# A change to a kernel

A Trainium2 kernel in raw Bass. Each change is traced through the code before it is run; then its result is given, and at the end why.

## The inputs

From the reference program:

~~~python
kernel_name = 'mk_adj_preln_d4_adj_r2_88bc3b'
~~~

The reference program's inputs, by name, type and shape:

~~~text
x: float32 [1354, 512]
adj: float32 [1354, 1354]
L1_gnn_adj_scaling_factor: float32 []
L1_gnn_weight: float32 [512, 512]
L1_gnn_wgt_alpha: float32 []
L1_gnn_act_alpha: float32 []
L1_gnn_act_alpha2: float32 []
L2_gnn_W1: float32 [512, 64]
L2_gnn_W2: float32 [64, 64]
L2_gnn_W3: float32 [512, 64]
L2_gnn_U1_0: float32 [512, 512]
L2_gnn_U1_1: float32 [512, 512]
L2_gnn_U2_0: float32 [512, 512]
L2_gnn_U2_1: float32 [512, 512]
L2_gnn_gamma: float32 [512]
L2_gnn_beta: float32 [512]
L3_gnn_W: float32 [8, 512, 64]
L3_gnn_a1: float32 [8, 64]
L3_gnn_a2: float32 [8, 64]
L3_gnn_W1: float32 [256, 512]
L3_gnn_b1: float32 [256]
L3_gnn_W2: float32 [128, 256]
L3_gnn_b2: float32 [128]
L3_gnn_W3: float32 [256, 128]
L3_gnn_b3: float32 [256]
L3_gnn_W4: float32 [512, 256]
L3_gnn_b4: float32 [512]
~~~

## The kernel

This version passes the check below. Parts that the changes do not touch are left out, as marked.

~~~python
import concourse.bass as bass
from concourse import mybir
F32 = mybir.dt.float32
BF16 = mybir.dt.bfloat16
ALU = mybir.AluOpType
ACT = mybir.ActivationFunctionType
AX_X = mybir.AxisListType.X
N, D, P = 1354, 512, 128
NT = -(-N // P)
NP = NT * P
DC = D // P
HEADS, HD, ATTN = 8, 64, 64
CHUNKS = [(0, 512), (512, 1024), (1024, N)]
MAGIC = 1.5 * 2.0 ** 23
ACT_LEVELS = 15.0
WGT_LEVELS = 7.0
LEAD_ROWS = ((range(0, 2), range(9, NT)),) * 2
OWN_ROWS = range(2, 9)
FIRST_PICK = 16
# ... lines 20 to 31 stand in the diff
        sup_done sup_a sup_b sup_c q_ready q_staged logits nmax exp_done pt_turned pt_copied
        att_done ln_stats ln_affine ln_tile pads_ready h3_ready h3_turned h3_copied g0_done g1_done qk_done
        g0_kept g1_kept xa_ready xa_turned xa_copied xu_done xu_kept g2_done qk2_done qk2_kept
        search_e search_s own_mid ctl lead_mid verdict lead_moved tally act_sum rk_ready g2_kept
        z_added qk_kept u_in x_spilled pick0 pick1 pick2 pick3 keep_ready gam_in beta_in x_beta
        y_ready y_a x3_ready x_back h4_ready h4_turned h4_copied wh_done wh_kept wh_prod scores_kept
        ed_turned ed_row wcat_in mask_done rows_out db0_in db1_in dmax_step dmax_kept ab_ready
        ab_turned ab_rows ab_out ab0_in ab1_in wh_staged low_ready t_ready t_own p_exp t_masked
        t_masked_own p_used h0_ready h1_ready head_kept inverses ev_b ev_c ev_exp enc_ready mlp_in
        o1_done o1_kept o2_done o2_kept o3_done o3_kept y4_done out_a out_ready out_stored
    """.split()
    S = {n: nc.alloc_semaphore(n) for n in sem_names}
    stage = {i: nc.alloc_semaphore(f"stage{i}_ended") for i in (7, 8, 9, 10)}
    WORDS = 53208
    arena = nc.alloc_sbuf_tensor("arena", [P, WORDS], F32)
    at = [0]
    def region(words):
        at[0] += words
        assert at[0] <= WORDS, at[0]
        return at[0] - words
    def view(off, words):
# ... lines 53 to 56 left out
    F = [nodes(o) for o in oF]
# ... lines 58 to 84 left out
    (deg, dinv, rsum, rinv, lna, lnb, rad, root, nmax, Zs, tau, lo, hi, Fm, mid, ge, kept, rk) = cols
# ... lines 86 to 91 left out
    bound, signs, base = deg, rsum, rad
# ... lines 93 to 103 left out
    stats = view(oQS, 6 * NT).rearrange("p (t s) -> p t s", s=6)
# ... lines 105 to 108 left out
    mean_var = view(oQS + 80, 2 * NT).rearrange("p (t j) -> p t j", j=2)
# ... lines 110 to 154 left out
    def tiles(body, after_two=None):
        def run(e):
            body(0, 0, 0)
            body(1, 1, 0)
            if after_two:
                after_two()
            with e.Fori(1, NT // 2) as p:
                body(2 * p, 0, p)
                body(2 * p + 1, 1, p)
            body(NT - 1, 0, NT // 2)
# ... lines 165 to 175 left out
    def col(c, t):
        return c[:, bass.ds(t, 1)]
# ... lines 178 to 187 left out
    G2_KEPT = [8, 13, 18, 23, 28, 33, 38, 42, 47, 52, 57]
    TURN_LATER = (1,)
    P_ADDED = ([8, 9, 10, 11, 11, 12, 13, 14, 15], [2, 3, 4, 6, 7, 9, 11, 12, 14, 15])
    PAIR = 2
    TRIALS = ROUNDS * PAIR
    MOVES = TRIALS - PAIR
    block = nc.Block()
    with block:
        @block.sync
        def _(e):
            def at_block(t, b):
                e.dma_start(ST[b], ins["adjT_blocks"][bass.ds(t, 1), :, :].rearrange("o p n -> (o p) n")).then_inc(S[f"at{b}_in"], 16)
            def split_block(t):
                if t >= 2:
                    e.wait_ge(S["a_rest"], t - 1)
                e.dma_start(PT[t % 2], ins["adjT_blocks"][t:t + 1, :, :].rearrange("o p n -> (o p) n")).then_inc(S[f"row{t % 2}_in"], 16)
            def load_at_blocks(used, first=0):
                for t in range(first, NT):
                    two_back(e, S[used], t)
                    at_block(t, t % 2)
# ... lines 208 to 216 stand in the diff
                e.dma_start(ST[b], ins["adj_rows"][t * P:(t + 1) * P, :]).then_inc(S[f"row{b}_in"], 16)
                e.dma_start(PT[b], ins["adjT_rows"][t * P:(t + 1) * P, :]).then_inc(S[f"row{b}_in"], 16)
            e.dma_start(scal[:, 0:5], ins["scalars"]).then_inc(S["scal_in"], 16)
            e.dma_start(w_raw.rearrange("p (c d) -> p c d", d=D), ins["L1_gnn_weight"].rearrange("(c p) d -> p c d", p=P)).then_inc(S["w_in"], 16)
            e.wait_ge(S["deg_done"], NT)
            e.wait_ge(S["rsum_done"], NT)
            for t in range(NT):
                two_back(e, S["p1_product"], t)
                at_block(t, t % 2)
                if t == 1:
                    split_block(0)
                    split_block(1)
                if t in BLOCKS_AT:
                    split_block(2 + BLOCKS_AT.index(t))
            e.wait_ge(S["q_a"], 1)
            e.dma_start(U[:, 0], ins["L2_gnn_U1_0"].rearrange("(c p) d -> p c d", p=P)).then_inc(S["u_in"], 16)
            e.dma_start(U[:, 1], ins["L2_gnn_U1_1"].rearrange("(c p) d -> p c d", p=P)).then_inc(S["u_in"], 16)
            e.wait_ge(S["p1_product"], NT)
            at_block(0, 0)
            at_block(1, 1)
# ... lines 237 to 243 left out
            e.dma_start(U[:, 0], ins["L2_gnn_U2_0"].rearrange("(c p) d -> p c d", p=P)).then_inc(S["u_in"], 16)
            e.dma_start(U[:, 1], ins["L2_gnn_U2_1"].rearrange("(c p) d -> p c d", p=P)).then_inc(S["u_in"], 16)
# ... lines 246 to 249 left out
            e.dma_start(gamma_b, ins["gamma_b"]).then_inc(S["gam_in"], 16)
            e.dma_start(beta_b, ins["beta_b"]).then_inc(S["beta_in"], 16)
            e.dma_start(F[1], spill.rearrange("(t p) d -> p t d", p=P)).then_inc(S["x_back"], 16)
            e.dma_start(Wcat, ins["Wcat"].rearrange("(c p) m -> p c m", p=P)).then_inc(S["wcat_in"], 16)
            e.dma_start(a1b, ins["a1_b"]).then_inc(S["wcat_in"], 16)
            e.dma_start(a2b, ins["a2_b"]).then_inc(S["wcat_in"], 16)
            end_stage(e, 7)
            def mask_rows(t, b, p):
                two_back(e, S["mask_done"], t)
                e.dma_start(ST[b], ins["adj_rows"][bass.ds(t * P, P), :]).then_inc(S[f"row{b}_in"], 16)
                e.dma_start(PT[b], ins["adjT_rows"][bass.ds(t * P, P), :]).then_inc(S[f"row{b}_in"], 16)
# ... lines 261 to 264 left out
            for b in range(2):
                e.dma_start(DB[b], rows_dram[b:b + 1, 0:N].to_broadcast([P, N])).then_inc(S[f"db{b}_in"], 16)
            with e.Fori(1, HEADS // 2) as p:
                for b in range(2):
                    e.wait_ge(S["dmax_kept"], 2 * p + b - 1)
                    e.dma_start(DB[b], rows_dram[bass.ds(2 * p + b, 1), 0:N].to_broadcast([P, N])).then_inc(S[f"db{b}_in"], 16)
# ... lines 271 to 273 left out
            def load_ab(h, b):
                for i in range(2):
                    e.dma_start(AB[b][i], rows_dram[bass.ds(h + 8 + 8 * i, 1), 0:N].to_broadcast([P, N])).then_inc(S[f"ab{b}_in"], 16)
# ... lines 277 to 283 left out
            e.dma_start(m1, ins["M1"].rearrange("(c p) m -> p c m", p=P)).then_inc(S["mlp_in"], 16)
            e.dma_start(m2, ins["M2"].rearrange("(c p) m -> p c m", p=P)).then_inc(S["mlp_in"], 16)
            e.dma_start(m3, ins["M3"]).then_inc(S["mlp_in"], 16)
            e.dma_start(m4, ins["M4"].rearrange("(c p) m -> p c m", p=P)).then_inc(S["mlp_in"], 16)
            e.dma_start(b4b, ins["b4_b"]).then_inc(S["mlp_in"], 16)
            e.dma_start(bcols[:, 0:5], ins["bcols"]).then_inc(S["mlp_in"], 16)
# ... lines 290 to 297 left out
        def _(e):
            e.memset(ident, 0.0).then_inc(S["const_id0"], 1)
            e.memset(identb, 0.0).then_inc(S["const_id0"], 1)
            e.memset(ones, 1.0).then_inc(S["const_id0"], 1)
            e.wait_ge(S["const_id0"], 3)
            e.affine_select(out=ident, in_=ident, compare_op=ALU.not_equal, fill=1.0, base=0,
                            pattern=[[-1, P]], channel_multiplier=1).then_inc(S["const_ready"], 1)
            e.affine_select(out=identb, in_=identb, compare_op=ALU.not_equal, fill=1.0, base=0,
                            pattern=[[-1, P]], channel_multiplier=1).then_inc(S["const_ready"], 1)
            e.wait_ge(S["ln_tile"], 2 * NT)
# ... lines 308 to 315 left out
            for s in range(2):
                e.wait_ge(S["exp_done"], NT * (s + 1))
                for g, rows in enumerate(LEAD_ROWS[s]):
# ... lines 319 to 322 left out
                    for j in range(TRIALS):
                        c = slice(rows[j % PAIR], rows[j % PAIR] + 1)
                        n = TRIALS * (2 * s + g) + j
                        e.wait_ge(S["act_sum"], 2 * n + 1)
                        step(e.tensor_scalar(ge[:, c], signs[:, c], float(N), mid[:, c], ALU.add, ALU.mult))
                        e.tensor_scalar(Fm[:, c], ge[:, c], 0.5, tau[:, c], ALU.mult, ALU.add).then_inc(S["tally"], 1)
            e.wait_ge(S["beta_in"], 16)
            e.wait_ge(S["x_back"], 16)
            for t in range(NT):
                e.tensor_tensor(out=F[1][:, t, :], in0=F[1][:, t, :], in1=beta_b, op=ALU.add).then_inc(S["x_beta"], 1)
            for i in (7, 8, 9, 10):
                end_stage(e, i)
            e.memset(encT[:, :, N:NP], 0.0)
            for h in range(HEADS):
                for i, k in enumerate(BY_POOL):
                    e.wait_ge(S["t_ready"], h * len(BY_POOL) + (i + 1))
                    e.tensor_tensor(out=TP[k % 4], in0=TP[k % 4], in1=maskT[:, k, 0:N], op=ALU.add).then_inc(S["t_masked"], 1)
        @block.scalar
        def _(e):
            roots = [0]
            def root_of(width_, first=0):
                roots[0] += 1
                e.wait_ge(S["sqrt_in"], roots[0])
# ... lines 346 to 366 stand in the diff
                two_back(e, S["sup_done"], t)
                e.activation(XIT[t % 2], bank(2 + t % 2, 256).bitcast(BF16), ACT.Copy).then_inc(S["xi_copied"], 1)
            def split_high(t):
                e.wait_ge(S[f"row{t % 2}_in"], ROWS_IN[t % 2] + 16 * (t // 2 + 1))
                if t >= 3:
                    e.wait_ge(S["p2_product"], t - 2)
                e.activation(A_PARTS[0][t % 3], PT[t % 2], ACT.Copy).then_inc(S["a_high"], 1)
            def split_mid(t):
                e.wait_ge(S["a_rest"], t + 1)
                e.activation(A_PARTS[1][t % 3], a_left, ACT.Copy).then_inc(S["a_mid"], 1)
            def relu_of(t, done):
                e.activation(F[1][:, t, :], F[0][:, t, :], ACT.Relu, scale=col(lna, t), bias=col(lnb, t)).then_inc(S[done], 1)
            for t in range(NT):
                if t:
                    copy_xi(t - 1)
                root_of(1, t)
                if t in SPLIT_AT:
                    split_high(SPLIT_AT.index(t))
                e.wait_ge(S["ln_tile"], t + 1)
                relu_of(t, "h1_ready")
# ... lines 387 to 395 left out
            for t in range(NT):
                if t + 3 < NT:
                    split_high(t + 3)
                root_of(1, t)
                if t + 3 < NT:
                    split_mid(t + 3)
                e.wait_ge(S["ln_tile"], NT + t + 1)
# ... lines 403 to 414 left out
            def softmax(s):
                def body(t, b, p):
                    if not isinstance(t, int) or t < NT - 1:
                        stage_q(s, t + 1, 1 - b)
                    e.wait_ge(S["nmax"], NT * s + t + 1)
                    e.activation(E[:, t, :], ps[:, b * 1536:b * 1536 + N], ACT.Exp, bias=col(nmax, t), accum_out=col(Zs, t)).then_inc(S["exp_done"], 1)
                return body
            def above(s, g, j):
# ... lines 423 to 430 left out
                e.activation(ACT_SCRATCH[0], E[:, t, :], ACT.Sign, bias=mid[:, t:t + 1],
                             accum_out=signs[:, t:t + 1]).then_inc(S["act_sum"], 1)
            def excess(s, g, j):
# ... lines 434 to 437 left out
                e.activation(ACT_SCRATCH[1], E[:, t, :], ACT.Relu, bias=mid[:, t:t + 1],
                             accum_out=bound[:, t:t + 1]).then_inc(S["act_sum"], 1)
            def judge(s, g, j):
# ... lines 441 to 444 left out
                e.activation(ge[:, t:t + 1], bound[:, t:t + 1], ACT.Sign, scale=-1.0, bias=Fm[:, t:t + 1]).then_inc(S["verdict"], 1)
            def move(s, g, j):
                t = LEAD_ROWS[s][g][j % PAIR]
                e.wait_ge(S["verdict"], TRIALS * (2 * s + g) + j + 1)
                e.activation(mid[:, t:t + 1], ge[:, t:t + 1], ACT.Identity, scale=width(j // PAIR + 1),
                             bias=mid[:, t:t + 1]).then_inc(S["lead_moved"], 1)
# ... lines 451 to 468 left out
            def scaled(t):
# ... lines 470 to 473 left out
                e.activation(XA[t % 2], bank(6 + t % 2), ACT.Identity, scale=rk[:, t:t + 1]).then_inc(S["xa_ready"], 1)
# ... lines 475 to 513 left out
                        keep_g2(t)
                if slot in TURNED[1]:
                    turned(1, TURNED[1].index(slot))
            stage_q(0, 0, 0)
            tiles(softmax(0))(e)
            lead(0, 0, visit_first)
            lead(0, 1, visit_first)
            for t in range(len(SCALED), NT):
                xa_turned(t - 1)
                scores(t - 1)
                if t < NT - 1:
                    turned(0, t + 1)
                scaled(t)
            xa_turned(NT - 1)
            scores(NT - 1)
            e.wait_ge(S["qk2_kept"], NT)
            stage_q(1, 0, 0)
            tiles(softmax(1))(e)
            lead(1, 0, visit_second)
            lead(1, 1, visit_second)
            for t in range(len(TURNED[1]), NT):
# ... lines 535 to 548 stand in the diff
            def keep_wh(t, b, p):
                e.wait_ge(S["h4_turned"], t + 1)
                two_back(e, S["wh_done"], t)
                e.activation(HT[b], bank(2 + b), ACT.Copy).then_inc(S["h4_copied"], 1)
                if not isinstance(t, int) or t < NT - 1:
                    h4(t + 1, 1 - b)
                e.wait_ge(S["wh_done"], t + 1)
                e.activation(Wh[:, t, :], bank(b), ACT.Copy).then_inc(S["wh_kept"], 1)
            h4(0, 0)
            tiles(keep_wh)(e)
            e.wait_ge(S["ed_turned"], 1)
            e.activation(QKT[0:8, :], ps[0:8, 4 * 512:4 * 512 + NP], ACT.Copy).then_inc(S["ed_row"], 1)
            e.wait_ge(S["ed_row"], 1)
            end_stage(e, 9)
            e.wait_ge(S["ab_turned"], 1)
            e.wait_ge(S["rows_out"], 16)
            e.activation(QKT[0:16, :], ps[0:16, 0:NP], ACT.Copy).then_inc(S["ab_rows"], 1)
            end_stage(e, 10)
            def head(h):
                b = h % 2
                if h >= 2:
                    e.wait_ge(S["p_used"], NT * (h - 1))
                e.activation(WS[b][:, :, b * HD:(b + 1) * HD], Wh[:, :, h * HD:(h + 1) * HD], ACT.Copy).then_inc(S["wh_staged"], 1)
                for k in range(NT):
# ... lines 573 to 577 left out
                    e.activation(PP[k % 4], TP[k % 4], ACT.Exp, bias=ed2[:, k, h:h + 1]).then_inc(S["p_exp"], 1)
# ... lines 579 to 599 left out
            for m in range(2):
                e.wait_ge(S["o1_done"], m + 1)
                e.activation(o1T[:, m, :], ps[:, m * 1536:m * 1536 + NP], ACT.Relu, bias=bcols[:, m:m + 1]).then_inc(S["o1_kept"], 1)
            e.wait_ge(S["o2_done"], 1)
            e.activation(o2T, ps[:, 0:NP], ACT.Relu, bias=bcols[:, 2:3]).then_inc(S["o2_kept"], 1)
            for m in range(2):
                e.wait_ge(S["o3_done"], m + 1)
                off = (1 - m) * 1536
                e.activation(o3T[:, m, :], ps[:, off:off + NP], ACT.Relu, bias=bcols[:, 3 + m:4 + m]).then_inc(S["o3_kept"], 1)
        @block.vector
        def _(e):
            chain = [0]
            roots = [0]
            def link(ins_):
                chain[0] += 1
                ins_.then_inc(S["link"], 1)
                e.wait_ge(S["link"], chain[0])
            def ts(out_, in_, s1, s2, op0, op1=None):
                if op1 is None:
                    return e.tensor_scalar(out_, in_, s1, None, op0)
                return e.tensor_scalar(out_, in_, s1, s2, op0, op1)
            def inverse_root(w, dst, first=0):
                r, q = root[:, first:first + w], rad[:, first:first + w]
                roots[0] += 1
                e.wait_ge(S["sqrt_out"], roots[0])
                link(e.reciprocal(dst, r))
                link(e.tensor_tensor(out=dst, in0=dst, in1=q, op=ALU.mult))
                link(e.tensor_tensor(out=dst, in0=dst, in1=r, op=ALU.add))
                link(ts(dst, dst, 0.5, None, ALU.mult))
                link(e.reciprocal(dst, dst))
            def layer_norm_stats(src):
                def body(t, b, p):
                    e.bn_stats(out=stats[:, t, :], in_=src[:, t, :]).then_inc(S["ln_stats"], 1)
                return body
            def layer_norm_columns(i):
                e.wait_ge(S["ln_stats"], NT * (i + 1))
                me, se, mo, so = (stats[:, :, j] for j in (1, 2, 4, 5))
                link(e.tensor_tensor(out=lt[0], in0=me, in1=mo, op=ALU.add))
                link(e.tensor_tensor(out=lt[1], in0=me, in1=mo, op=ALU.subtract))
                link(e.tensor_tensor(out=lt[1], in0=lt[1], in1=lt[1], op=ALU.mult))
                link(e.tensor_tensor(out=lt[2], in0=se, in1=so, op=ALU.add))
                link(ts(lt[2], lt[2], 1.0 / D, EPS, ALU.mult, ALU.add))
                e.scalar_tensor_tensor(out=rad, in0=lt[1], scalar=0.25, in1=lt[2], op0=ALU.mult, op1=ALU.add).then_inc(S["sqrt_in"], 1)
                inverse_root(NT, lna)
                e.scalar_tensor_tensor(out=lnb, in0=lt[0], scalar=-0.5, in1=lna, op0=ALU.mult, op1=ALU.mult).then_inc(S["ln_affine"], 1)
            def weight_spread():
                e.wait_ge(S["wtot_done"], 1)
                link(ts(small[:, 1:2], bank(3, 1), 1.0 / (D * D), None, ALU.mult))
                link(ts(w_cen, w_raw, small[:, 1:2], None, ALU.subtract))
                e.scalar_tensor_tensor(out=w_raw, in0=w_cen, scalar=1.0, in1=w_cen, op0=ALU.mult, op1=ALU.mult,
                                       accum_out=small[:, 2:3]).then_inc(S["wsq_ready"], 1)
            def weight_levels():
                e.wait_ge(S["wtot2_done"], 1)
                ts(rad[:, 0:1], bank(4, 1), 1.0 / (D * D - 1), None, ALU.mult).then_inc(S["sqrt_in"], 1)
                inverse_root(1, small[:, 3:4])
                e.wait_ge(S["scal_in"], 16)
                link(e.reciprocal(small[:, 4:8], scal[:, 0:4]))
                link(ts(w_cen, w_cen, small[:, 3:4], small[:, 5:6], ALU.mult, ALU.mult))
                link(ts(w_cen, w_cen, -1.0, 1.0, ALU.max, ALU.min))
                link(ts(w_cen, w_cen, WGT_LEVELS, MAGIC, ALU.mult, ALU.add))
                link(ts(wq.rearrange("p c d -> p (c d)"), w_cen, MAGIC, None, ALU.subtract))
                link(e.tensor_tensor(out=small[:, 8:9], in0=scal[:, 1:2], in1=scal[:, 2:3], op=ALU.mult))
                link(ts(small[:, 8:9], small[:, 8:9], 1.0 / (ACT_LEVELS * WGT_LEVELS), None, ALU.mult))
# ... lines 663 to 672 stand in the diff
                e.scalar_tensor_tensor(out=Smat[:, t, :], in0=ST[b], scalar=0.0, in1=PT[b], op0=ALU.add, op1=ALU.add,
                                       accum_out=col(deg, t)).then_inc(S["deg_done"], 1)
            def start_root(t):
                e.wait_ge(S["deg_done"], t + 1)
                link(ts(col(deg, t), col(deg, t), 0.5, 1.0, ALU.mult, ALU.add))
                e.tensor_scalar(col(rad, t), col(deg, t), 1e-30, None, ALU.max).then_inc(S["sqrt_in"], 1)
            def scale_h(t):
                inverse_root(1, col(dinv, t), t)
                link(e.scalar_tensor_tensor(out=col(dinv, t), in0=col(deg, t), scalar=0.0, in1=col(dinv, t), op0=ALU.is_gt, op1=ALU.mult))
# ... lines 682 to 690 stand in the diff
            link(ts(rinv, rsum, 1.0, 1e-12, ALU.add, ALU.max))
            link(e.reciprocal(rinv, rinv))
            e.wait_ge(S["w_in"], 16)
            e.tensor_reduce(out=small[:, 0:1], in_=w_raw, op=ALU.add, axis=AX_X).then_inc(S["wsum_ready"], 1)
            for t in range(NT):
                b = t % 2
                e.wait_ge(S["l0_product"], t + 1)
                if t >= 2:
                    e.wait_ge(S["l0_scaled"], t - 1)
                e.scalar_tensor_tensor(out=XA[b], in0=bank(t % 8), scalar=0.5, in1=F[1][:, t, :], op0=ALU.mult, op1=ALU.add).then_inc(S["l0_half"], 1)
                e.wait_ge(S["l0_half"], NT + t + 1)
                ts(F[2][:, t, :], XA[b], col(dinv, t), None, ALU.mult).then_inc(S["l0_scaled"], 1)
                if t == EARLY - 1:
# ... lines 704 to 720 stand in the diff
                    e.wait_ge(S["a_low"], t)
                e.tensor_tensor(out=a_left, in0=PT[t % 2], in1=A_PARTS[0][t % 3], op=ALU.subtract).then_inc(S["a_rest"], 1)
            def split_low(t):
                e.wait_ge(S["a_mid"], t + 1)
                if t >= 3:
                    e.wait_ge(S["p2_product"], t - 2)
                e.tensor_tensor(out=A_PARTS[2][t % 3], in0=a_left, in1=A_PARTS[1][t % 3], op=ALU.subtract).then_inc(S["a_low"], 1)
            def quantise_input(t):
                b = t % 2
                e.wait_ge(S["h1_ready"], t + 1)
                two_back(e, S["q_ready"], t)
                ts(QT[b], F[1][:, t, :], small[:, 6:7], 1.0, ALU.mult, ALU.min).then_inc(S["q_a"], 1)
                e.wait_ge(S["q_a"], t + 1)
                ts(SQ[b], QT[b], ACT_LEVELS, MAGIC, ALU.mult, ALU.add).then_inc(S["q_b"], 1)
                e.wait_ge(S["q_b"], t + 1)
                two_back(e, S["xi_turned"], t)
                ts(XI[b], SQ[b], MAGIC, None, ALU.subtract).then_inc(S["xi_ready"], 1)
            def quantise_support(t):
                b = t % 2
                e.wait_ge(S["sup_done"], t + 1)
                ts(QT[b], bank(4 + b), small[:, 8:9], 0.0, ALU.mult, ALU.max).then_inc(S["sup_a"], 1)
                e.wait_ge(S["sup_a"], t + 1)
                ts(SQ[b], QT[b], small[:, 7:8], 1.0, ALU.mult, ALU.min).then_inc(S["sup_b"], 1)
                e.wait_ge(S["sup_b"], t + 1)
                ts(QT[b], SQ[b], ACT_LEVELS, MAGIC, ALU.mult, ALU.add).then_inc(S["sup_c"], 1)
                e.wait_ge(S["sup_c"], t + 1)
                ts(q16[:, t, :], QT[b], MAGIC, None, ALU.subtract).then_inc(S["q_ready"], 1)
            for t in range(NT):
                e.wait_ge(S["p1_product"], t + 1)
                e.tensor_tensor(out=F[0][:, t, :], in0=bank(t % 2), in1=F[0][:, t, :], op=ALU.add).then_inc(S["p1_added"], 1)
                e.wait_ge(S["p1_added"], t + 1)
# ... lines 752 to 758 stand in the diff
                if t in SPLIT_AT:
                    split_low(SPLIT_AT.index(t))
            quantise_support(NT - 2)
            quantise_support(NT - 1)
            for t in range(NT):
                e.wait_ge(S["p2_product"], t + 1)
                e.scalar_tensor_tensor(out=F[0][:, t, :], in0=bank(6 + t % 2), scalar=small[:, 9:10], in1=F[0][:, t, :],
                                       op0=ALU.mult, op1=ALU.add).then_inc(S["p2_added"], 1)
                e.wait_ge(S["p2_added"], t + 1)
# ... lines 768 to 774 stand in the diff
                def body(t, b, p):
                    e.wait_ge(S["logits"], NT * s + t + 1)
                    e.tensor_reduce(out=col(nmax, t), in_=ps[:, b * 1536:b * 1536 + N], op=ALU.max, axis=AX_X, negate=True).then_inc(S["nmax"], 1)
                return body
            passes, mids = [0], [0]
            def halve(rows, r):
                own, cs, before = len(rows), slice(rows[0], rows[-1] + 1), passes[0]
                for j, t in enumerate(rows):
                    if passes[0] >= 2:
                        e.wait_ge(S["search_e"], passes[0] - 1)
                    e.scalar_tensor_tensor(out=OWN_SCRATCH[passes[0] % 2], in0=E[:, t, :], scalar=mid[:, t:t + 1], in1=E[:, t, :],
                                           op0=ALU.is_gt, op1=ALU.mult, accum_out=Fm[:, t:t + 1]).then_inc(S["search_e"], 1)
                    passes[0] += 1
                    if j == 0:
                        ts(base[:, cs], mid[:, cs], width(r + 1), None, ALU.subtract).then_inc(S["search_s"], 1)
                e.wait_ge(S["search_e"], before + own)
                e.tensor_tensor(out=ge[:, cs], in0=Fm[:, cs], in1=tau[:, cs], op=ALU.is_ge).then_inc(S["search_s"], 1)
                mids[0] += 1
                e.wait_ge(S["search_s"], 2 * mids[0])
                e.scalar_tensor_tensor(out=mid[:, cs], in0=ge[:, cs], scalar=width(r), in1=base[:, cs],
                                       op0=ALU.mult, op1=ALU.add).then_inc(S["own_mid"], 1)
                e.wait_ge(S["own_mid"], mids[0])
            def begin_own(rows):
                cs = slice(rows[0], rows[-1] + 1)
                link(ts(tau[:, cs], Zs[:, cs], P_TOP, None, ALU.mult))
                link(e.memset(mid[:, cs], 0.5))
            def end_own(rows):
                cs = slice(rows[0], rows[-1] + 1)
                link(e.tensor_copy(lo[:, cs], mid[:, cs]))
                link(ts(hi[:, cs], mid[:, cs], 2.0 ** -ROUNDS, None, ALU.add))
            def end_lead(s, g):
                cs = slice(LEAD_ROWS[s][g][0], LEAD_ROWS[s][g][-1] + 1)
                e.wait_ge(S["verdict"], TRIALS * (2 * s + g + 1))
                link(ts(lo[:, cs], ge[:, cs], 0.0, 2.0 ** -ROUNDS, ALU.is_lt, ALU.mult))
                link(e.tensor_tensor(out=hi[:, cs], in0=lo[:, cs], in1=mid[:, cs], op=ALU.subtract))
                link(ts(lo[:, cs], hi[:, cs], 2.0 ** -ROUNDS, None, ALU.subtract))
            def add_p3(t):
                e.wait_ge(S["p3_product"], t + 1)
                e.wait_ge(S["g0_kept"], t + 1)
                e.scalar_tensor_tensor(out=F[2][:, t, :], in0=bank(6 + t % 2), scalar=rinv[:, t:t + 1], in1=F[2][:, t, :],
                                       op0=ALU.mult, op1=ALU.add).then_inc(S["p3_added"], 1)
            def add_p4(t):
                e.wait_ge(S["p4_product"], t + 1)
                e.wait_ge(S["xu_kept"], t + 1)
                e.scalar_tensor_tensor(out=F[0][:, t, :], in0=bank(6 + t % 2), scalar=rinv[:, t:t + 1], in1=F[0][:, t, :],
                                       op0=ALU.mult, op1=ALU.add).then_inc(S["p4_added"], 1)
            def add_attention(t):
                e.wait_ge(S["att_done"], NT + t + 1)
                e.wait_ge(S["rk_ready"], NT + t + 1)
                e.scalar_tensor_tensor(out=F[0][:, t, :], in0=bank(6 + t % 2), scalar=rk[:, t:t + 1], in1=F[0][:, t, :],
                                       op0=ALU.mult, op1=ALU.add).then_inc(S["z_added"], 1)
                e.wait_ge(S["z_added"], t + 1)
                layer_norm_stats(F[0])(t, t % 2, 0)
            def select(s, t, b, in_bracket):
# ... lines 829 to 832 left out
                e.scalar_tensor_tensor(out=Pt, in0=Et, scalar=col(hi, t), in1=Et, op0=ALU.is_gt, op1=ALU.mult,
                                       accum_out=col(Fm, t)).then_inc(S["pick0"], 1)
                e.wait_ge(S["pick0"], n + 1)
                e.tensor_tensor(out=Rem[b], in0=col(tau, t), in1=col(Fm, t), op=ALU.subtract).then_inc(S["pick1"], 1)
                e.scalar_tensor_tensor(out=Et, in0=Et, scalar=col(lo, t), in1=Et, op0=in_bracket, op1=ALU.mult).then_inc(S["pick1"], 1)
                e.wait_ge(S["pick1"], 2 * n + 2)
                e.tensor_tensor_scan(sc[:, 1:N + 1], Et, Pt, 0.0, ALU.add, ALU.subtract).then_inc(S["pick2"], 1)
# ... lines 840 to 842 left out
                e.scalar_tensor_tensor(out=Pt, in0=Pt, scalar=1.0, in1=Et, op0=ALU.mult, op1=ALU.max,
                                       accum_out=col(kept, t)).then_inc(S["keep_ready"], 1)
                e.wait_ge(S["keep_ready"], n + 1)
                e.reciprocal(col(rk, t), col(kept, t)).then_inc(S["rk_ready"], 1)
# ... lines 847 to 851 left out
                        add_attention(t - 2)
            for s, add_p in enumerate((add_p3, add_p4)):
                tiles(row_max(s))(e)
                e.wait_ge(S["exp_done"], NT * (s + 1))
                begin_own(OWN_ROWS)
                for r in range(ROUNDS):
                    halve(OWN_ROWS, r)
                    for t, after in enumerate(P_ADDED[s]):
                        if after == r:
                            add_p(t)
                    if r == FIRST_PICK - 1:
                        end_lead(s, 0)
                        for i, t in enumerate(LEAD_ROWS[s][0]):
                            select_rows(s, (t,))
                            if i >= 2 + len(P_ADDED[s]) - NT:
                                add_p(NT - 2 + i)
                end_own(OWN_ROWS)
                select_rows(s, OWN_ROWS)
                end_lead(s, 1)
                select_rows(s, LEAD_ROWS[s][1])
# ... lines 872 to 878 stand in the diff
                e.tensor_tensor(out=XA[b], in0=XA[b], in1=gamma_b, op=ALU.mult).then_inc(S["y_a"], 1)
                e.wait_ge(S["y_a"], t + 1)
                e.wait_ge(S["x_beta"], t + 1)
                e.tensor_tensor(out=F[0][:, t, :], in0=XA[b], in1=F[1][:, t, :], op=ALU.add).then_inc(S["x3_ready"], 1)
                e.wait_ge(S["x3_ready"], t + 1)
# ... lines 884 to 890 stand in the diff
                if not isinstance(t, int) or t >= 1:
                    e.wait_ge(S["scores_kept"], 2 * t)
                for i, ab in enumerate((a1b, a2b)):
                    e.tensor_tensor(out=prod[i], in0=Wh[:, t, :], in1=ab, op=ALU.mult).then_inc(S["wh_prod"], 1)
                for i, dst in enumerate((es[:, t, :], ed[:, t, :])):
                    e.wait_ge(S["wh_prod"], 2 * t + i + 1)
                    e.tensor_reduce(out=dst, in_=prod[i].rearrange("p (h d) -> p h d", d=HD), op=ALU.add, axis=AX_X).then_inc(S["scores_kept"], 1)
                e.wait_ge(S[f"row{b}_in"], 32 * (p + 1) + ROWS_AGAIN[b])
                ts(mneg[:, t, :], ST[b], 0.0, FAR, ALU.is_le, ALU.mult)
                ts(maskT[:, t, :], PT[b], 0.0, FAR, ALU.is_le, ALU.mult).then_inc(S["mask_done"], 1)
            tiles(scores)(e)
            e.wait_ge(S["scores_kept"], 2 * NT)
            e.wait_ge(S["wh_done"], NT)
            for b in range(2):
                link(e.memset(WS[b][:, :, (1 - b) * HD:(2 - b) * HD], 1.0))
            end_stage(e, 9)
            def dmax(b):
                for t in range(NT):
                    e.tensor_tensor_reduce(out=junk[t], in0=DB[b], in1=mneg[:, t, 0:N], scale=1.0, scalar=4 * FAR,
                                           op0=ALU.add, op1=ALU.max, accum_out=Dst[b][:, t:t + 1]).then_inc(S["dmax_step"], 1)
# ... lines 911 to 928 left out
            link(e.tensor_tensor(out=c1, in0=Dm, in1=es, op=ALU.add))
# ... lines 930 to 932 left out
            link(ts(ed8, ed, 1.0 - ALPHA, None, ALU.mult))
            ts(ed2, ed, ALPHA, None, ALU.mult).then_inc(S["ab_ready"], 1)
            end_stage(e, 10)
            def invert(pair):
                e.wait_ge(S["head_kept"], 12 * (pair + 1))
                e.reciprocal(sums, sums).then_inc(S["inverses"], 1)
            def divide(pair):
# ... lines 940 to 944 left out
                ts(neg, heads2, 0.0, None, ALU.min).then_inc(S["ev_c"], 1)
            def elu(pair):
                e.wait_ge(S["ev_exp"], pair + 1)
                dst = encT[:, pair, 0:N]
                e.scalar_tensor_tensor(out=dst, in0=neg, scalar=-1.0, in1=heads2, op0=ALU.add, op1=ALU.max).then_inc(S["enc_ready"], 1)
            def head(h):
                b = h % 2
                e.wait_ge(S[f"ab{b}_in"], 32 * (h // 2 + 1))
# ... lines 953 to 956 left out
                for k in range(NT):
                    ring_free(e, S["p_exp"], h, k)
                    e.scalar_tensor_tensor(out=TP[k % 4], in0=AB[b][0], scalar=ed8[:, k, h:h + 1], in1=low,
                                           op0=ALU.add, op1=ALU.max).then_inc(S["t_own" if k in BY_VECTOR else "t_ready"], 1)
                    if k - 1 in BY_VECTOR:
# ... lines 962 to 964 left out
                        e.tensor_tensor(out=T, in0=T, in1=maskT[:, k - 1, 0:N], op=ALU.add).then_inc(S["t_masked_own"], 1)
# ... lines 966 to 973 left out
            def finish(t, b, p):
                e.wait_ge(S["y4_done"], t + 1)
                two_back(e, S["out_ready"], t)
                e.tensor_tensor(out=XA[b], in0=bank(6 + b), in1=b4b, op=ALU.add).then_inc(S["out_a"], 1)
                e.wait_ge(S["out_a"], t + 1)
                e.tensor_tensor(out=F[0][:, t, :], in0=XA[b], in1=F[0][:, t, :], op=ALU.add).then_inc(S["out_ready"], 1)
            tiles(finish)(e)
        @block.tensor
        def _(e):
            def product(acc, lhs, rhs, last_open=False):
                for k in range(NT):
                    last = e.matmul(acc, lhs[:, k, :], rhs[:, k, :], start=(k == 0), stop=(k == NT - 1 and not last_open))
                return last
            def adjacency_product(name, rhs, base_bank, loads_before, free, with_self):
                def body(t, b, p):
                    e.wait_ge(S[f"at{b}_in"], 16 * (loads_before[b] + p + 1))
                    two_back(e, S[free], t)
                    last = product(bank(base_bank + b), STk[b], rhs, with_self)
                    if with_self:
                        last = e.matmul(bank(base_bank + b), ident, rhs[:, t, :], start=False, stop=True)
                    last.then_inc(S[f"{name}_product"], 1)
                return body
            e.wait_ge(S["const_id0"], 3)
            e.wait_ge(S["const_ready"], 2)
            e.wait_ge(S["attn_w_in"], 48)
# ... lines 999 to 1011 stand in the diff
                    e.wait_ge(S["l0_half"], NT + 4)
                    e.matmul(bank(3, 1), ones, small[:, 0:1], start=True, stop=True).then_inc(S["wtot_done"], 1)
                if t == EARLY + 1:
                    e.wait_ge(S["wsq_ready"], 1)
                    e.wait_ge(S["l0_half"], NT + 5)
                    e.matmul(bank(4, 1), ones, small[:, 2:3], start=True, stop=True).then_inc(S["wtot2_done"], 1)
            for t in range(EARLY, NT):
                if t >= 8:
                    e.wait_ge(S["l0_half"], NT + t - 7)
                for k in range(NT):
                    last = e.matmul(bank(t % 8), Smat[:, k, t * P:(t + 1) * P], F[1][:, k, :], start=(k == 0), stop=(k == NT - 1))
                last.then_inc(S["l0_product"], 1)
                sum_weights(t)
            e.wait_ge(S["l0_scaled"], NT)
            def turn_xi(t):
                b = t % 2
                e.wait_ge(S["xi_ready"], t + 1)
                two_back(e, S["xi_copied"], t)
                for c in range(DC):
                    last = e.transpose(bank(2 + b, 256).bitcast(BF16)[:, c * P:(c + 1) * P], XI[b][:, c * P:(c + 1) * P], identb)
# ... lines 1032 to 1096 left out
            def logits(s):
                def body(t, b, p):
                    e.wait_ge(S["q_staged"], NT * s + t + 1)
                    two_back(e, S["exp_done"], t, NT * s)
                    for a, z in CHUNKS:
                        last = e.matmul(ps[:, b * 1536 + a:b * 1536 + z], QS[b], QKT[:, a:z], start=True, stop=True)
                    last.then_inc(S["logits"], 1)
                return body
# ... lines 1105 to 1240 left out
def kernel(**inputs):
# ... lines 1242 to 1272 left out
    ins = {n: nc.dram_tensor(n, a.shape, mb.dt.from_np(a.dtype), kind="ExternalInput").ap() for n, a in arrays.items()}
# ... lines 1274 to 1276 left out
    build(nc, ins, out, spill, rows)
    r = run(nc, [arrays], core_ids=[0])
    return r.results[0]["out"]
~~~

## The check

Each version is built for the chip and then run in the instruction-level simulator with its race detector on. The run must end, and the outputs must be finite and agree with the reference within bounds. A version can fail by a data race, a semaphore race, a deadlock, NaN or inf, wrong values, a read of memory that it has not written, or a refusal by the build. The simulator fills memory that was never written with NaN and refuses most reads of bytes that still belong to an earlier tile.

## Change 1, to the kernel above

~~~diff
--- before.py
+++ after.py
@@ -20,12 +20,13 @@
 ROUNDS = 24
 P_TOP = 0.9
 EPS = 1e-5
-EARLY = 7
+EARLY = 8
+X_PARTS = {0: 1, 1: 3, 3: NT}
 FAR = -1.0e30
 ALPHA = 0.2
 def build(nc, ins, out, spill, rows_dram):
     sem_names = """
-        const_id0 const_ready x_in scal_in w_in attn_w_in wsum_ready wtot_done wsq_ready wtot2_done
+        const_id0 const_ready x0_in x1_in x3_in scal_in w_in attn_w_in wsum_ready wtot_done wsq_ready wtot2_done
         w12_done w12_kept sqrt_in sqrt_out link row0_in row1_in deg_done rsum_done l0_product
         l0_scaled l0_half at0_in at1_in p1_product p1_added a_high a_rest a_mid a_low p2_product
         p2_added p3_product p3_added p4_product p4_added q_a q_b xi_ready xi_turned xi_copied
@@ -208,9 +209,11 @@
             e.dma_start(w1t, ins["W1T"]).then_inc(S["attn_w_in"], 16)
             e.dma_start(w2, ins["L2_gnn_W2"]).then_inc(S["attn_w_in"], 16)
             e.dma_start(WQK[:, :, ATTN:], ins["L2_gnn_W3"].rearrange("(c p) m -> p c m", p=P)).then_inc(S["attn_w_in"], 16)
-            e.dma_start(F[0], ins["x"].rearrange("(t p) d -> p t d", p=P)).then_inc(S["x_in"], 16)
             for t in range(NT):
                 b = t % 2
+                if t in X_PARTS:
+                    last = X_PARTS[t]
+                    e.dma_start(F[0][:, t:last, :], ins["x"][t * P:last * P, :].rearrange("(t p) d -> p t d", p=P)).then_inc(S[f"x{t}_in"], 16)
                 if t >= 2:
                     e.wait_ge(S["deg_done"], t - 1)
                     e.wait_ge(S["rsum_done"], t - 1)
@@ -346,21 +349,16 @@
                 e.activation(root[:, first:first + width_], rad[:, first:first + width_], ACT.Sqrt).then_inc(S["sqrt_out"], 1)
             e.wait_ge(S["w12_done"], 1)
             e.activation(WQK[:, :, 0:ATTN], ps[:, 7 * 512:7 * 512 + DC * ATTN].rearrange("p (c m) -> p c m", m=ATTN), ACT.Copy).then_inc(S["w12_kept"], 1)
-            def norm_relu(ready, i):
-                e.wait_ge(S["ln_affine"], i + 1)
-                def body(t, b, p):
-                    e.activation(F[1][:, t, :], F[0][:, t, :], ACT.Relu, scale=col(lna, t), bias=col(lnb, t)).then_inc(S[ready], 1)
-                return body
-            root_of(NT)
-            h0 = norm_relu("h0_ready", 0)
             for t in range(NT):
                 b = t % 2
-                h0(t, b, 0)
+                root_of(1, t)
+                e.wait_ge(S["ln_affine"], t + 1)
+                e.activation(F[1][:, t, :], F[0][:, t, :], ACT.Relu, scale=col(lna, t), bias=col(lnb, t)).then_inc(S["h0_ready"], 1)
+                root_of(1, t)
                 e.wait_ge(S[f"row{b}_in"], 32 * (t // 2 + 1))
                 if t >= 1:
                     e.wait_ge(S["rsum_done"], t)
                 e.activation(F[2][:, 0:3, :].rearrange("p t d -> p (t d)")[:, 0:NP], ST[b], ACT.Copy, accum_out=col(rsum, t)).then_inc(S["rsum_done"], 1)
-                root_of(1, t)
             root_of(1)
             def copy_xi(t):
                 e.wait_ge(S["xi_turned"], t + 1)
@@ -535,14 +533,14 @@
                 turned(1, t)
             end_stage(e, 7)
             root_of(NT)
-            e.wait_ge(S["ln_affine"], 2)
+            e.wait_ge(S["ln_affine"], NT + 1)
             def y_norm(t, b, p):
                 two_back(e, S["x3_ready"], t)
                 e.activation(XA[b], F[0][:, t, :], ACT.Identity, scale=col(lna, t), bias=col(lnb, t)).then_inc(S["y_ready"], 1)
             tiles(y_norm)(e)
             end_stage(e, 8)
             root_of(NT)
-            e.wait_ge(S["ln_affine"], 3)
+            e.wait_ge(S["ln_affine"], NT + 2)
             def h4(t, b):
                 two_back(e, S["h4_turned"], t)
                 e.activation(XA[b], F[0][:, t, :], ACT.Relu, scale=col(lna, t), bias=col(lnb, t)).then_inc(S["h4_ready"], 1)
@@ -663,10 +661,17 @@
                 link(e.tensor_tensor(out=small[:, 9:10], in0=scal[:, 0:1], in1=small[:, 4:5], op=ALU.mult))
                 link(e.tensor_tensor(out=small[:, 9:10], in0=small[:, 9:10], in1=scal[:, 3:4], op=ALU.mult))
                 link(ts(small[:, 9:10], small[:, 9:10], 1.0 / ACT_LEVELS, None, ALU.mult))
-            e.wait_ge(S["x_in"], 16)
-            for t in range(NT):
-                layer_norm_stats(F[0])(t, t % 2, 0)
-            layer_norm_columns(0)
+            def norm_begin(t):
+                link(e.bn_stats(out=stats[:, t, :], in_=F[0][:, t, :]))
+                link(e.bn_aggr(out=mean_var[:, t, :], in_=stats[:, t, :]))
+                ts(col(rad, t), mean_var[:, t, 1:2], 0.25, 0.25 * EPS, ALU.mult, ALU.add).then_inc(S["sqrt_in"], 1)
+            def norm_end(t, done):
+                roots[0] += 1
+                e.wait_ge(S["sqrt_out"], roots[0])
+                link(e.reciprocal(col(lna, t), col(root, t)))
+                link(e.scalar_tensor_tensor(out=col(lna, t), in0=col(lna, t), scalar=col(rad, t), in1=col(root, t), op0=ALU.mult, op1=ALU.add))
+                link(e.reciprocal(col(lna, t), col(lna, t)))
+                e.tensor_scalar(col(lnb, t), mean_var[:, t, 0:1], col(lna, t), -1.0, ALU.mult, ALU.mult).then_inc(S[done], 1)
             def sum_rows(t):
                 b = t % 2
                 e.wait_ge(S[f"row{b}_in"], 32 * (t // 2 + 1))
@@ -682,9 +687,13 @@
                 e.wait_ge(S["h0_ready"], t + 1)
                 ts(F[1][:, t, :], F[1][:, t, :], col(dinv, t), None, ALU.mult).then_inc(S["l0_half"], 1)
             for t in range(NT):
-                sum_rows(t)
+                if t in X_PARTS:
+                    e.wait_ge(S[f"x{t}_in"], 16)
+                norm_begin(t)
                 if t:
                     scale_h(t - 1)
+                sum_rows(t)
+                norm_end(t, "ln_affine")
                 start_root(t)
             scale_h(NT - 1)
             e.wait_ge(S["rsum_done"], NT)
@@ -704,17 +713,6 @@
                     weight_spread()
                 if t == EARLY + 1:
                     weight_levels()
-            def norm_begin(t):
-                link(e.bn_stats(out=stats[:, t, :], in_=F[0][:, t, :]))
-                link(e.bn_aggr(out=mean_var[:, t, :], in_=stats[:, t, :]))
-                ts(col(rad, t), mean_var[:, t, 1:2], 0.25, 0.25 * EPS, ALU.mult, ALU.add).then_inc(S["sqrt_in"], 1)
-            def norm_end(t):
-                roots[0] += 1
-                e.wait_ge(S["sqrt_out"], roots[0])
-                link(e.reciprocal(col(lna, t), col(root, t)))
-                link(e.scalar_tensor_tensor(out=col(lna, t), in0=col(lna, t), scalar=col(rad, t), in1=col(root, t), op0=ALU.mult, op1=ALU.add))
-                link(e.reciprocal(col(lna, t), col(lna, t)))
-                e.tensor_scalar(col(lnb, t), mean_var[:, t, 0:1], col(lna, t), -1.0, ALU.mult, ALU.mult).then_inc(S["ln_tile"], 1)
             def split_left(t):
                 e.wait_ge(S["a_high"], t + 1)
                 if t:
@@ -752,7 +750,7 @@
                 norm_begin(t)
                 if t >= 2:
                     quantise_support(t - 2)
-                norm_end(t)
+                norm_end(t, "ln_tile")
                 if t in SPLIT_AT:
                     split_left(SPLIT_AT.index(t))
                 quantise_input(t)
@@ -768,7 +766,7 @@
                 norm_begin(t)
                 if t + 3 < NT:
                     split_left(t + 3)
-                norm_end(t)
+                norm_end(t, "ln_tile")
                 if t + 3 < NT:
                     split_low(t + 3)
             def row_max(s):
@@ -872,7 +870,7 @@
             add_attention(NT - 2)
             add_attention(NT - 1)
             end_stage(e, 7)
-            layer_norm_columns(1)
+            layer_norm_columns(0)
             e.wait_ge(S["gam_in"], 16)
             def finish_y(t, b, p):
                 e.wait_ge(S["y_ready"], t + 1)
@@ -884,7 +882,7 @@
                 layer_norm_stats(F[0])(t, b, p)
             tiles(finish_y)(e)
             end_stage(e, 8)
-            layer_norm_columns(2)
+            layer_norm_columns(1)
             e.wait_ge(S["wcat_in"], 48)
             def scores(t, b, p):
                 e.wait_ge(S["wh_kept"], t + 1)
@@ -999,13 +997,13 @@
             for c in range(DC):
                 last = e.matmul(bank(7)[:, c * ATTN:(c + 1) * ATTN], w1t[:, c * P:(c + 1) * P], w2, start=True, stop=True)
             last.then_inc(S["w12_done"], 1)
+            e.wait_ge(S["w12_kept"], 1)
             for k in range(NT):
                 e.wait_ge(S["l0_half"], k + 1)
                 for t in range(EARLY):
                     last = e.matmul(bank(t), Smat[:, k, t * P:(t + 1) * P], F[1][:, k, :], start=(k == 0), stop=(k == NT - 1))
                     if k == NT - 1:
                         last.then_inc(S["l0_product"], 1)
-            e.wait_ge(S["w12_kept"], 1)
             def sum_weights(t):
                 if t == EARLY:
                     e.wait_ge(S["wsum_ready"], 1)
~~~

### Trace

1. The hunks, in order.
- Constants: `EARLY` goes from 7 to 8 and `X_PARTS = {0: 1, 1: 3, 3: NT}` is new. Semaphore `x_in` becomes `x0_in`, `x1_in`, `x3_in`.
- Sync: one load of `F[0]` becomes three, issued inside the row loop at t=0, 1, 3.
- Scalar, start: the whole-width root and `norm_relu` are replaced by a per-tile root, relu and second root; the row sum now comes after both roots.
- Scalar, later: `ln_affine` waits become NT+1 and NT+2.
- Vector: `norm_begin`/`norm_end` move up and `norm_end` takes a semaphore name. Bulk statistics go. The row loop interleaves norm, `scale_h`, `sum_rows` and `start_root`.
- Vector, later: `norm_end(t, "ln_tile")` twice; `layer_norm_columns` indices become 0 and 1.
- Tensor: the wait on `w12_kept` moves before the first product loop, which now fills banks 0 to 7.

2. Input slices. N=1354 gives NT=11, NP=1408. The slices are tiles [0,1), [1,3), [3,11), so all 11 are covered once. The old rearrange of the whole `x` into NT tiles implies 1408 rows, and `last * P` ends at 1408. Vector waits 16 on `x0_in` at t=0, on `x1_in` at t=1, on `x3_in` at t=3, each before `norm_begin(t)`. Each semaphore has one DMA, so 16 means all data landed. Scalar reads `F[0][:, t, :]` only after `ln_affine >= t+1`, which follows that wait. No printed line still waits on `x_in`.

3. Can the third slice be reached? Sync at t=2 waits `deg_done >= 1` and `rsum_done >= 1`; at t=3 it issues the x slice before its waits for 2. Vector needs `x3_in` only after its t=2 pass, which needs `row0_in >= 64` from sync t=2. That needs Scalar's first row sum, which needs root 1, relu 0, root 2 and `row0_in >= 32`. All are supplied by vector t=0, which waits for nothing later. No cycle there.

4. Root numbering. Vector increments of `sqrt_in`: `norm_begin(0)`=1, `start_root(0)`=2, `norm_begin(1)`=3, `start_root(1)`=4, and so on to 22. Vector `roots`: `norm_end(0)`=1; at t=1 `scale_h(0)` takes 2, then `norm_end(1)` takes 3; at t=2 `scale_h(1)` takes 4, `norm_end(2)` takes 5; at t=10 `scale_h(9)` takes 20, `norm_end(10)` 21; the trailing `scale_h(10)` takes 22. Scalar does roots 2t+1 and 2t+2 in each t, with `root_of(1, t)` both times. Numbers and columns agree. The extra `root_of(1)` is 23, matched by `weight_levels`.

5. Does the engine order deadlock? Vector t=1: `norm_begin(1)` needs only x. `scale_h(0)` needs `sqrt_out >= 2` and `h0_ready >= 1`, both issued by Scalar t=0. `sum_rows(1)` needs `row1_in >= 32`, issued with no wait. `norm_end(1)` needs root 3; Scalar gets there after row sum 0. Scalar t=1 then waits `ln_affine >= 2` and `sqrt_in >= 4`, given by vector later in the same pass without needing Scalar again. At t=5, `sum_rows(5)` needs `row1_in >= 96`, from sync after `deg_done >= 4` and `rsum_done >= 4`. Row sum 3 follows root 8, and `norm_end(5)`'s root 11 is not needed for it. The pass at t=10 has the same form. Closed.

6. Are `rad` and `root` column t reused safely? `norm_begin(t)` writes `rad` t, Scalar reads it, `norm_end(t)` reads `rad` and `root` in a `link`ed instruction. `start_root(t)` overwrites `rad` t afterwards, and Scalar overwrites `root` t only at `sqrt_in >= 2t+2`. `scale_h(t-1)` touches column t-1 while Scalar writes column t. The unlinked write of `rad` t is ordered for vector through `sqrt_in`, Scalar and `sqrt_out`. The Trainium skill's vector-engine page says DRAIN does not make a same-engine read-after-write safe; here `bn_stats`, `bn_aggr`, the reciprocals and the combined step each carry `link`, so each dependent read has its wait.

7. Arithmetic. `rad` = (var+EPS)/4, `root` = sqrt(var+EPS)/2. `rad/root + root` = sqrt(var+EPS), whose reciprocal is `lna`; `lnb` = -mean·`lna`. This equals the old affine. Padding rows have EPS in the root, so nothing infinite arises.

8. `stats` takes words oQS+0 to 65 and `mean_var` oQS+80 to 101: disjoint. `mean_var` is now used earlier, and whether another buffer live at that time covers those 22 words depends on left-out layout lines, so no finding can rest on it. The next `mean_var` write comes after `h0_ready` returned through Scalar's wait on `ln_affine`, which orders the final `lnb` instruction.

9. `F[1]` and `Smat`. Relu t writes `F[1]` t; `scale_h(t)` waits `h0_ready >= t+1`, scales, increments `l0_half`. Tensor's k trip waits `l0_half >= k+1`. `Smat[:, k]` finished before, since `start_root(k)` waits `deg_done >= k+1` and `scale_h(k)` follows. Scalar's scratch in `F[2]` tiles 0 to 2 has `rsum_done >= t` between writers, and vector waits `rsum_done >= NT` before its `F[2]` writes.

10. Bank 7. The w1/w2 product is there, and Scalar copies it with `w12_kept`. With `EARLY`=8 the first loop writes `bank(7)`; does it erase the product or collide with the read? `e.wait_ge(S["w12_kept"], 1)` now stands before k=0. Scalar's copy is preceded by only `w12_done >= 1`, so it cannot block. Eight open groups each have their own bank, so no `start` clears another's bits.

11. Later products and sums. t=8 writes bank 0 after `l0_half >= 12`; t=9 bank 1 after 13; t=10 bank 2 after 14. Vector's halves give 12, 13, 14 for t=0, 1, 2, so readers are done. Weight sum 1 runs after product 8, in bank 3 after 15; vector calls `weight_spread` at t=7, having posted 19, so both sides meet. Sum 2 runs after product 9, in bank 4 after 16 and `wsq_ready`; vector calls `weight_levels` at t=9, after `l0_product >= 10`. While vector reads bank 3 or 4, Tensor writes 1 or 2. The final wait `l0_scaled >= 11` follows `weight_levels`, covering later reuse of these banks.

12. Later counters. `ln_stats` now gets its first 11 from `add_attention` and 22 after `finish_y`: columns(0) waits 11 and columns(1) waits 22. `ln_affine` reaches 11 in the first loop, then 12 and 13, matching NT+1 and NT+2. `ln_tile` gets 22, as GpSimd's `2 * NT` asks. Relative root counters advance equally on both engines.

13. Weighing. No fault was found in the printed lines. The riskiest new access is Tensor's write of bank 7 at k=0, closed by the moved `w12_kept` wait; next is the shared `rad`/`root` column, closed by the links and the numbering in step 4. The remaining doubt is the early life of `mean_var` in unprinted layout. The forecast is a pass.

Verdict before the run: it passes the check (chance of passing: 88 in 100).

### Result

The version passed the check. It also gave the right result on a Trainium2 chip.

## Why change 1 passed

A near version failed with a semaphore race:

~~~text
SemaphoreRace: DVE (I-4462) waits for semaphore $102 x_in >= 16, which can be met by SP (I-55) (incremented it to 16) and also by SP (I-61) (incremented it to 48): on hardware the wait may pass after either.
~~~

From that version to this one:

~~~diff
--- before.py
+++ after.py
@@ -22,9 +22,10 @@
 EPS = 1e-5
 EARLY = 8
+X_PARTS = {0: 1, 1: 3, 3: NT}
 FAR = -1.0e30
 ALPHA = 0.2
 def build(nc, ins, out, spill, rows_dram):
     sem_names = """
-        const_id0 const_ready x_in scal_in w_in attn_w_in wsum_ready wtot_done wsq_ready wtot2_done
+        const_id0 const_ready x0_in x1_in x3_in scal_in w_in attn_w_in wsum_ready wtot_done wsq_ready wtot2_done
         w12_done w12_kept sqrt_in sqrt_out link row0_in row1_in deg_done rsum_done l0_product
         l0_scaled l0_half at0_in at1_in p1_product p1_added a_high a_rest a_mid a_low p2_product
@@ -211,5 +212,7 @@
             for t in range(NT):
                 b = t % 2
-                e.dma_start(F[0][:, t, :], ins["x"][t * P:(t + 1) * P, :]).then_inc(S["x_in"], 16)
+                if t in X_PARTS:
+                    last = X_PARTS[t]
+                    e.dma_start(F[0][:, t:last, :], ins["x"][t * P:last * P, :].rearrange("(t p) d -> p t d", p=P)).then_inc(S[f"x{t}_in"], 16)
                 if t >= 2:
                     e.wait_ge(S["deg_done"], t - 1)
@@ -685,5 +688,6 @@
                 ts(F[1][:, t, :], F[1][:, t, :], col(dinv, t), None, ALU.mult).then_inc(S["l0_half"], 1)
             for t in range(NT):
-                e.wait_ge(S["x_in"], 16 * (t + 1))
+                if t in X_PARTS:
+                    e.wait_ge(S[f"x{t}_in"], 16)
                 norm_begin(t)
                 if t:
~~~

The place most easily broken is the split load of `F[0]`. Sync issues the x loads for t=0 and t=1 with no intervening wait, so several are in flight at once. What keeps this right is that each load has a semaphore of its own: `.then_inc(S[f"x{t}_in"], 16)` on Sync and `e.wait_ge(S[f"x{t}_in"], 16)` on Vector, for t=0, 1 and 3. Sixteen can then come only from the slice about to be read.

The near version put every tile's load on `x_in` and waited `16 * (t + 1)`. Its message names `x_in >= 16`, so likely the t=0 wait. I-55 brings it to 16 and I-61 to 48. That fits three loads, since the t=2 load stands before the first `deg_done` wait.

The rule comes from the message and from the Trainium skill's DMA page: a DMA's sixteen increments arrive per engine, so two DMAs in flight on one semaphore can fill the count before the first has landed. That harm in the near version on a chip is not run.

The other risks close too. The root numbers pair up to 23, and the moved `w12_kept` wait guards bank 7 before `range(EARLY)` reaches it.

The trace in hindsight. Step 2 decided it: "Each semaphore has one DMA, so 16 means all data landed", which is what the near version lacked.

Step 3, "All are supplied by vector t=0", is false: `row0_in` comes from Sync's two row loads at t=0, and relu 0 and the roots run on Scalar.

Step 8, "The next `mean_var` write comes after `h0_ready` returned", is false: `norm_begin(1)` stands before `scale_h(0)`, which holds the `h0_ready` wait. The two writes use different columns of `mean_var`, so nothing breaks.

Step 8 also left open what else shares those words, on left-out layout lines; the passing run and the chip result settle that for this program. Step 2's 1408 rows of `x` were inferred from the rearrange.

To carry over. When one load is split into several DMAs that can be in flight together, check that a wait meant for one slice cannot be met early by another slice's DMA. Give each slice its own semaphore, or check that every load the wait does not count is ordered after the wait or after the increments that the wait counts.
